# A change to a kernel

A Trainium2 kernel in raw Bass. Each change is traced through the code before it is run; then its result is given, and at the end why.

## The inputs

The reference program's inputs, by name, type and shape:

~~~text
x: float32 [1024, 512]
src: int32 [16384]
dst: int32 [16384]
L0_gnn_W: float32 [512, 512]
L0_gnn_b: float32 [512]
L0_mix_W_in: float32 [512, 512]
L0_mix_b_in: float32 [512]
L0_mix_Wq: float32 [64, 32]
L0_mix_Wk: float32 [64, 32]
L0_mix_Wv: float32 [64, 64]
L0_mix_W_out: float32 [512, 512]
L0_mix_b_out: float32 [512]
L0_ffn_gate_w: float32 [512, 16]
L0_ffn_w1: float32 [16, 512, 256]
L0_ffn_b1: float32 [16, 256]
L0_ffn_w2: float32 [16, 256, 512]
L0_ffn_b2: float32 [16, 512]
L0_ffn_sw1: float32 [512, 256]
L0_ffn_sb1: float32 [256]
L0_ffn_sw2: float32 [256, 512]
L0_ffn_sb2: float32 [512]
L1_gnn_wc: float32 [512, 512]
L1_gnn_wn: float32 [512, 512]
L1_gnn_bias: float32 [512]
L1_mix_w_qkv: float32 [512, 1536]
L1_mix_w_proj: float32 [512, 512]
L1_mix_b_proj: float32 [512]
L1_ffn_Wg: float32 [512, 64]
L1_ffn_bg: float32 [64]
L1_ffn_W1: float32 [64, 512, 256]
L1_ffn_b1: float32 [64, 256]
L1_ffn_W2: float32 [64, 256, 512]
L1_ffn_b2: float32 [64, 512]
L1_ffn_gamma: float32 [512]
L1_ffn_beta: float32 [512]
~~~

## The kernel

This version passes the check below. Parts that the changes do not touch are left out, as marked.

~~~python
from contextlib import ExitStack
import concourse.bass as bass
from concourse import mybir
ALU = mybir.AluOpType
ACT = mybir.ActivationFunctionType
AX_X = mybir.AxisListType.X
F32 = mybir.dt.float32
F32R = mybir.dt.float32r
F16 = mybir.dt.float16
BF16 = mybir.dt.bfloat16
I32 = mybir.dt.int32
U32 = mybir.dt.uint32
RMAX = bass.bass_isa.ReduceOp.max
ds = bass.ds
P = 128
N = 1024
D = 512
NE = 16384
T = N // P
K = D // P
HEADS = 8
DH = D // HEADS
SLICE = 32
GRP = 4 * P
NG = NE // GRP
SHIFT = NG * T
HID = 256
HJ = HID // P
E0 = 16
CAP = N // E0
E1 = 64
C = 80
NC = -(-N // C)
U = 4
MAXT = E1 + (2 * N - E1) // C + U
MAXT -= MAXT % U
EPS = 1e-5
EXACT = 2048
def build(nc, A, out):
    with ExitStack() as ctx:
        def sb(name, shape, dt=F32):
            return ctx.enter_context(nc.sbuf_tensor(name, shape, dt))
        def rounded(name, shape):
            return nc.alloc_sbuf_tensor_at(name, shape, F32R, offset=-(-nc.sbuf_base // 32) * 32)
# ... lines 45 to 56 left out
        def S(name):
            name = name[:-1] if name[:-1] in adds else name
            if name not in sems:
                sems[name] = ctx.enter_context(nc.semaphore(name))
            return sems[name]
        def count(name, n):
            return S(name), n + (adds[name[:-1]] * int(name[-1]) if name[:-1] in adds else 0)
        toks = [nc.dram_tensor(f"tok{L}_scratch", (N, D), F32).ap() for L in range(2)]
        accs = [nc.dram_tensor(f"acc{b}_scratch", (N, D), F32).ap() for b in range(2)]
        chosen_d = nc.dram_tensor("chosen_scratch", (2 * N, D), F32).ap()
        X = sb("X", [P, T, D])
        XN = sb("XN", [P, T, D])
        XT = sb("XT", [P, K, N])
        H_lo = rounded("H_lo", [P, T, D])
        H = sb("H", [P, T, D])
        CT = sb("CT", [P, T, N])
        AT = rounded("AT", [P, T, N])
# ... lines 74 to 76 left out
        W = sb("W", [P, 4, K, D])
        BC = sb("BC", [P, 5, D])
        BG = sb("BG", [P, E1])
# ... lines 80 to 99 left out
        BDQ = sb("BDQ", [P, 2 * SLICE])
        BDK = sb("BDK", [P, 2 * SLICE])
        BDV = sb("BDV", [P, 2 * DH])
        GW = sb("GW", [P, K, E0 + E1])
# ... lines 104 to 110 left out
        most = sb("most", [P, 2])
# ... lines 112 to 119 left out
        KV = sb("KV", [P, D])
        PR = sb("PR", [P, T, E1])
# ... lines 122 to 141 left out
        PS = ctx.enter_context(nc.psum_tensor("PS", [P, 8, 512], F32))
# ... lines 143 to 155 left out
        XM = ATf[:, 0:4096].rearrange("p (c n) -> p c n", c=K)
        V = ATf[:, 4096:8192].rearrange("p (t n) -> p t n", t=T)
        Q = B1[:, :].rearrange("p (t n) -> p t n", t=T)
        OT = B1[:, :].rearrange("p (c n) -> p c n", c=K)
        KTr = XN[:, :, :].rearrange("p a b -> p (a b)").rearrange("p (c n) -> p c n", c=K)
        QT = KTr
        KR = H
        SHT = B1[:, 0:2048].rearrange("p (j n) -> p j n", j=HJ)
        PT = B1[0:E0, 2048:3072]
        PTW = B1[0:E0, 3072:4096]
        O1 = CTf[:, 0:512].rearrange("p (t e) -> p t e", t=T)
        O2 = CTf[:, 512:1024].rearrange("p (t e) -> p t e", t=T)
        MB = CTf[:, 1024:1280].bitcast(BF16).rearrange("p (t e) -> p t e", t=T)
        SWW = CTf[:, 1280:1792].rearrange("p (t e) -> p t e", t=T)
        SL = CTf[:, 1792:2304].rearrange("p (t e) -> p t e", t=T)
        SLT = CTf[:, 2304:2816].rearrange("p (t e) -> p t e", t=T)
        SWT = CTf[0:E1, 2816:3840]
# ... lines 173 to 176 left out
        EW = [ATf[:, u * 2048:(u + 1) * 2048] for u in range(U)]
        EW1 = [w[:, 0:1024].rearrange("p (k n) -> p k n", k=K) for w in EW]
        EW2 = [w[:, 1024:2048].rearrange("p (j n) -> p j n", j=HJ) for w in EW]
        def expert_space(f, n):
            g = [f[0:n, u * D:(u + 1) * D] for u in range(U)]
            at = U * D
            gt = [f[:, at + b * K * n:at + (b + 1) * K * n].rearrange("p (k n) -> p k n", k=K) for b in range(2)]
            at += 2 * K * n
            ht = [f[:, at + b * HJ * n:at + (b + 1) * HJ * n].rearrange("p (j n) -> p j n", j=HJ) for b in range(2)]
            return g, gt, ht
# ... lines 187 to 190 left out
        YG = [CTf[:, m * 2 * D:(m + 1) * 2 * D].rearrange("p (c n) -> p c n", c=2) for m in range(T)]
        rows = CTf[0:C, 7424:7424 + 3 * MAXT].rearrange("p (a e) -> p a e", e=MAXT)
        place_ge = Hf[:, 1024:1024 + 2 * T * NC].rearrange("p (a c) -> p a c", a=2 * T)
        RB = XT[:, :, :].rearrange("p a b -> p (a b)").rearrange("p (t n) -> p t n", t=T)
        lane_hot = Hf[:, 2048:4096].rearrange("p (a n) -> p a n", a=2 * T)[:, :, 0:C]
        tile_hot = CTf[:, 4096:4096 + 2 * T * MAXT].rearrange("p (a n) -> p a n", a=2 * T)
        def norm_banks(n):
            return (4, 5, 6) if n % 2 else (0, 1, 2, 3)
# ... lines 199 to 201 left out
        def _(sp):
            def rows2(dram, q):
                return dram.rearrange("(t p) d -> p t d", p=P)[:, 2 * q:2 * q + 2, :]
# ... lines 205 to 217 left out
            sp.dma_start(cols_sm[:, 192:196], A["L0_mix_b_in"].rearrange("(c p) -> p c", p=P),
                         allow_slow_non_contiguous=True).then_inc(S("bias_in"), 16)
            sp.dma_start(cols_sm[:, 196:198], A["L0_ffn_sb1"].rearrange("(c p) -> p c", p=P),
                         allow_slow_non_contiguous=True).then_inc(S("bias_in"), 16)
            sp.wait_ge(*count("bd_zero", 3))
            for h in range(2):
                r = slice(h * DH, (h + 1) * DH)
                sp.dma_start(BDQ[r, h * SLICE:(h + 1) * SLICE], A["L0_mix_Wq"]).then_inc(S("bd_in"), 16)
                sp.dma_start(BDK[r, h * SLICE:(h + 1) * SLICE], A["L0_mix_Wk"]).then_inc(S("bd_in"), 16)
                sp.dma_start(BDV[r, h * DH:(h + 1) * DH], A["L0_mix_Wv"]).then_inc(S("bd_in"), 16)
            sp.dma_start(W[:, 2], wv(A["L0_mix_W_out"])).then_inc(S("wout_in"), 16)
            sp.dma_start(GW[:, :, 0:E0], wv(A["L0_ffn_gate_w"])).then_inc(S("gate_in"), 16)
# ... lines 230 to 243 left out
            sp.wait_ge(*count("mix_ready0", T))
            sp.dma_start(W[:, 2], qkv[:, :, 2 * D:3 * D]).then_inc(S("wv_in"), 16)
            sp.wait_ge(*count("xn_ready1", T))
            sp.dma_start(toks[0].rearrange("(t p) d -> p t d", p=P), XN[:, :, :]).then_inc(S("tok_out"), 16)
            def load0(i, u):
                e = U * i + u
                sp.dma_start(EW1[u], A["L0_ffn_w1"][ds(e, 1)].rearrange("a (k p) n -> p (a k) n", p=P)
                             ).then_inc(S(f"ew{u}_in0"), 16)
                sp.dma_start(EW2[u], A["L0_ffn_w2"][ds(e, 1)].rearrange("a (k p) n -> p (a k) n", p=P)
                             ).then_inc(S(f"ew{u}_in0"), 16)
# ... lines 254 to 263 left out
            for q in range(T // 2):
                for b, dst in enumerate((X, XN)):
                    sp.dma_start(dst[:, 2 * q:2 * q + 2, :], rows2(accs[b], q)).then_inc(S(f"x_in{q}"), 16)
            sp.wait_ge(*count("shared_ready", T))
            sp.dma_start(W[:, 0], qkv[:, :, D:2 * D]).then_inc(S("wk_in"), 16)
            sp.wait_ge(*count("h_ready1", T))
# ... lines 270 to 276 left out
            sp.wait_ge(*count("xn_ready3", T))
            sp.dma_start(toks[1].rearrange("(t p) d -> p t d", p=P), XN[:, :, :]).then_inc(S("tok_out"), 16)
            sp.wait_ge(*count("table_ready", 3))
            turns = sp.value_load(trow_i[0:1, P:P + 1], min_val=3, max_val=MAXT // U)
            def load1(i, u):
                e = sp.value_load(trow_i[0:1, ds(U * i + u, 1)], min_val=0, max_val=E1 - 1)
                sp.dma_start(EW1[u], A["L1_ffn_W1"][ds(e, 1)].rearrange("a (k p) n -> p (a k) n", p=P)
                             ).then_inc(S(f"ew{u}_in1"), 16)
                sp.dma_start(EW2[u], A["L1_ffn_W2"][ds(e, 1)].rearrange("a (k p) n -> p (a k) n", p=P)
                             ).then_inc(S(f"ew{u}_in1"), 16)
# ... lines 287 to 303 left out
        def _(pool):
# ... lines 305 to 307 left out
            pool.memset(BDK[:, :], 0.0).then_inc(S("bd_zero"), 1)
            pool.memset(BDV[:, :], 0.0).then_inc(S("bd_zero"), 1)
            pool.memset(onescol[:, :], 1.0).then_inc(S("consts"), 1)
            pool.memset(ones_b[:, :], 1.0).then_inc(S("consts"), 1)
# ... lines 312 to 323 left out
            def bias(n, row):
                for m in range(T):
                    pool.wait_ge(*count(f"xn_ready{n}", m + 1))
                    pool.tensor_tensor(X[:, m, :], X[:, m, :], BC[:, row, :], ALU.add).then_inc(S(f"x_biased{n}"), 1)
            pool.wait_ge(*count("bias_in", 16 * 8))
            bias(0, 1)
            pool.tensor_tensor(BC[:, 3, :], BC[:, 3, :], BC[:, 4, :], ALU.add).then_inc(S("biases_added"), 1)
            for m in range(T):
                pool.wait_ge(*count("h_done0", m + 1))
                pool.tensor_tensor(H[:, m, :], H[:, m, :], BC[:, 0, :], ALU.add).then_inc(S("h_biased"), 1)
            pool.wait_ge(*count("most_part", 1))
            pool.partition_all_reduce(most[:, 1:2], most[:, 0:1], P, RMAX).then_inc(S("most_all"), 1)
            pool.wait_ge(*count("most_all", 1))
            pool.tensor_copy(most_i[:, :], most[0:1, 1:2]).then_inc(S("most_ready"), 1)
            bias(1, 2)
            def gather0(i, u):
                e = U * i + u
                pool.tensor_copy(icur[0:CAP, u:u + 1], ic0[:, ds(e, 1)]).then_inc(S("icur_set"), 1)
                pool.wait_ge(*count("icur_set", e + 1))
                pool.sem_inc(S("pool_passed"))
                pool.indirect_dma_start(G0[u], None, toks[0], bass.IndirectOffsetOnAxis(ap=icur[0:CAP, u:u + 1], axis=0)
                                        ).then_inc(S(f"g{u}_in0"), 16)
            def scatter0(i, u):
                e = U * i + u
                b = u % 2
                pool.wait_ge(*count(f"scattered{b}", 16 * (U // 2 * i + u // 2)))
                pool.tensor_copy(iout[0:CAP, u:u + 1], ic0[:, ds(e, 1)]).then_inc(S("iout_set"), 1)
                pool.wait_ge(*count("iout_set", e + 1))
                pool.wait_ge(*count("ey_done0", e + 1))
                pool.sem_inc(S("pool_passed"))
                pool.indirect_dma_start(accs[b], bass.IndirectOffsetOnAxis(ap=iout[0:CAP, u:u + 1], axis=0), Y0[b], None,
                                        compute_op=ALU.add).then_inc(S(f"scattered{b}"), 16)
            pool.wait_ge(*count("ic0_ready", 1))
            pool.wait_ge(*count("tok_out", 16))
            pool.wait_ge(*count("mix_ready0", T))
            for u in range(U):
# ... lines 360 to 367 left out
            for m in range(T):
                if m == 0:
                    pool.wait_ge(*count("ey_ready0", E0))
                pool.tensor_copy(AT[:, m, :], CT[:, m, :]).then_inc(S("counts_rounded"), 1)
            pool.wait_ge(*count("biases_added", 1))
            bias(2, 3)
            pool.wait_ge(*count("late_in", 48))
            bias(3, 1)
            def gather1(i, u, first=False):
                e = U * i + u
                if not first:
                    pool.wait_ge(*count(f"g{u}_in1", 16 * i))
                    pool.wait_ge(*count("eT_ready1", e + (1 - U)))
                pool.tensor_copy(icur[0:C, u:u + 1], rows_i[:, 0, ds(e, 1)]).then_inc(S("rows_set"), 1)
                pool.wait_ge(*count("rows_set", e + 1))
                pool.sem_inc(S("pool_passed"))
                pool.indirect_dma_start(G1[u], None, toks[1], bass.IndirectOffsetOnAxis(ap=icur[0:C, u:u + 1], axis=0),
                                        bounds_check=N - 1, oob_is_err=False).then_inc(S(f"g{u}_in1"), 16)
            def scatter1(i, u):
                e = U * i + u
                pool.wait_ge(*count(f"y1_out{u}", 16 * i))
                pool.tensor_copy(iout[0:C, u:u + 1], rows_i[:, 1, ds(e, 1)]).then_inc(S("outs_set"), 1)
                pool.wait_ge(*count("outs_set", e + 1))
                pool.wait_ge(*count("ey_done1", e + 1))
                pool.sem_inc(S("pool_passed"))
                pool.indirect_dma_start(chosen_d, bass.IndirectOffsetOnAxis(ap=iout[0:C, u:u + 1], axis=0), Y1[u], None,
                                        bounds_check=2 * N - 1, oob_is_err=False).then_inc(S(f"y1_out{u}"), 16)
            pool.wait_ge(*count("rows_ready", 1))
            pool.wait_ge(*count("table_ready", 3))
            pool.wait_ge(*count("tok_out", 32))
            turns = pool.value_load(trow_i[0:1, P:P + 1], min_val=3, max_val=MAXT // U)
            for u in range(U):
# ... lines 400 to 409 left out
        def _(act):
            def norm_root(n, m):
                act.wait_ge(*count(f"var_ready{n}", m + 1))
                act.activation(sd[:, m:m + 1], mv[:, m, 1:2], ACT.Sqrt, bias=epsc[:, 0:1]).then_inc(S(f"sd_ready{n}"), 1)
            def evict_xT(n, m):
                act.wait_ge(*count(f"xT_ready{n}", m + 1))
                act.activation(XT[:, :, m * P:(m + 1) * P],
                               PS[:, norm_banks(n)[m % len(norm_banks(n))], :].rearrange("p (k n) -> p k n", k=K), ACT.Copy
                               ).then_inc(S(f"xT_done{n}"), 1)
            def norm(n, lag):
                for m in range(T + lag):
                    if m < T:
                        norm_root(n, m)
                    if m >= lag:
                        evict_xT(n, m - lag)
            act.wait_ge(*count("consts", 8))
            for k in range(K):
                act.wait_ge(*count("wT_ready", k + 1))
                act.activation(W[:, 3, k, :], PS[:, 4 + k, :], ACT.Copy).then_inc(S("wT_done"), 1)
            norm(0, 1)
            act.wait_ge(*count("grow_ready", 1))
            def evict_h(m):
                act.wait_ge(*count("h_ready0", m + 1))
                act.activation(H[:, m, :], PS[:, 4 + m % 3, :], ACT.Copy).then_inc(S("h_done0"), 1)
            start = 0
            for m in range(T):
# ... lines 436 to 470 left out
            def exp_q(L):
                for t in range(T):
                    w = HEADS * (SLICE if L == 0 else DH)
                    act.wait_ge(*count(f"q_shifted{L}", t + 1))
                    act.activation(Q[:, t, 0:w], Q[:, t, 0:w], ACT.Exp).then_inc(S(f"q_exp{L}"), 1)
            def evict_v(L):
                for m in range(T):
                    act.wait_ge(*count(f"v_ready{L}", m + 1))
                    act.activation(V[:, m, :], PS[:, 4 + m % 4, :], ACT.Copy).then_inc(S(f"v_done{L}"), 1)
            def exp_k(L, g):
                act.wait_ge(*count(f"kmax_ready{L}", g + 1))
                act.activation(KTr[:, g, :], KTr[:, g, :], ACT.Exp, bias=kmax[:, g:g + 1],
                               accum_out=ksum[:, g:g + 1]).then_inc(S(f"k_exp{L}"), 1)
            def evict_kr(L):
                w = HEADS * (SLICE if L == 0 else DH)
                per = 512 // w
                for i in range(T // per):
                    act.wait_ge(*count(f"kr_ready{L}", i + 1))
                    for j in range(per):
                        ins = act.activation(KR[:, i * per + j, 0:w], PS[:, i % 4, j * w:(j + 1) * w], ACT.Copy)
                    ins.then_inc(S(f"kr_done{L}"), 1)
            def evict_qT(L):
                for i in range(2 * (2 if L == 0 else K)):
                    act.wait_ge(*count(f"qT_ready{L}", i + 1))
                    act.activation(QT[:, i // 2, (i % 2) * 512:(i % 2 + 1) * 512], PS[:, 4 + i % 4, :], ACT.Copy
                                   ).then_inc(S(f"qT_done{L}"), 1)
            def evict_oT(L):
                for i in range(2 * K):
                    act.wait_ge(*count(f"oT_ready{L}", i + 1))
                    act.activation(OT[:, i // 2, (i % 2) * 512:(i % 2 + 1) * 512], PS[:, 4 + i % 4, :], ACT.Copy
                                   ).then_inc(S(f"oT_done{L}"), 1)
            def softmax_exp(n):
                act.wait_ge(*count(f"logit_shifted{n}", 1))
                w = (E0, E1)[n]
                act.activation(PR[:, :, 0:w], PR[:, :, 0:w], ACT.Exp).then_inc(S(f"logit_exp{n}"), 1)
            act.wait_ge(*count("bias_in", 16 * 8))
            act.wait_ge(*count("gnn_ready0", T))
            for i in range(2 * K):
                act.wait_ge(*count("xm_ready", i + 1))
                act.activation(XM[:, i // 2, (i % 2) * 512:(i % 2 + 1) * 512], PS[:, 4 + i % 4, :], ACT.Identity,
                               bias=cols_sm[:, 192 + i // 2:193 + i // 2]).then_inc(S("xm_done"), 1)
            for i in range(4):
                act.wait_ge(*count("k_ready0", i + 1))
                act.activation(KTr[:, i // 2, (i % 2) * 512:(i % 2 + 1) * 512], PS[:, i % 4, :], ACT.Copy
                               ).then_inc(S("k_done0"), 1)
            evict_v(0)
            for g in range(2):
                exp_k(0, g)
            exp_q(0)
            evict_kr(0)
            evict_qT(0)
            evict_oT(0)
            norm(1, 3)
            softmax_exp(0)
            for i in range(2 * HJ):
                act.wait_ge(*count("sh_ready", i + 1))
                act.activation(SHT[:, i // 2, (i % 2) * 512:(i % 2 + 1) * 512], PS[:, 4 + i % 4, :],
                               ACT.Gelu_apprx_tanh, bias=cols_sm[:, 196 + i // 2:197 + i // 2]
                               ).then_inc(S("sh_done"), 1)
            def expert(L, i, u, first):
                e = U * i + u
                n, gt, ht = (CAP, GT0, HT0) if L == 0 else (C, GT1, HT1)
                b = u % 2
                act.wait_ge(*count(f"eT_ready{L}", e + 1))
                if not (first and u < 2):
                    act.wait_ge(*count(f"eh_ready{L}", e - 1))
                act.activation(gt[b].rearrange("p k n -> p (k n)"), PS[:, b, 0:K * n], ACT.Copy
                               ).then_inc(S(f"eT_done{L}"), 1)
                act.wait_ge(*count(f"eh_ready{L}", e + 1))
                if not (first and u < 2):
                    act.wait_ge(*count(f"ey_ready{L}", e - 1))
                if L == 1:
                    x = act.value_load(trow_i[0:1, ds(e, 1)], min_val=0, max_val=E1 - 1)
                    bias = [cols_sm[:, ds(x + (32 + j * E1), 1)] for j in range(HJ)]
                else:
                    bias = [cols_sm[:, ds(e + j * E0, 1)] for j in range(HJ)]
                for j in range(HJ):
                    ins = act.activation(ht[b][:, j, :], PS[:, 2 + b, j * n:(j + 1) * n],
                                         ACT.Gelu_apprx_tanh if L == 0 else ACT.Relu, bias=bias[j])
                ins.then_inc(S(f"eh_done{L}"), 1)
            for u in range(U):
                expert(0, 0, u, True)
            with act.Fori(1, E0 // U) as i:
                for u in range(U):
                    expert(0, i, u, False)
            norm(2, 1)
            for m in range(T):
                act.wait_ge(*count("h_ready1", m + 1))
                act.activation(H_hi[:, m, :], PS[:, 4 + m % 4, :], ACT.Copy).then_inc(S("h1_rounded"), 1)
            for i in range(2 * K):
                act.wait_ge(*count("k_low", i + 1))
                k = KTr[:, i // 2, (i % 2) * 512:(i % 2 + 1) * 512]
                act.activation(k, k, ACT.Exp).then_inc(S("k_elu"), 1)
            evict_v(1)
            for g in range(K):
                exp_k(1, g)
            exp_q(1)
            evict_kr(1)
            evict_qT(1)
            evict_oT(1)
            norm(3, 3)
            softmax_exp(1)
            act.wait_ge(*count("swT_ready", 1))
            for h in range(2):
                act.activation(SWT[:, h * 512:(h + 1) * 512], PS[0:E1, 4 + h, :], ACT.Copy).then_inc(S("swT_done"), 1)
            for m in range(T):
                act.wait_ge(*count("rb_ready1", m + 1))
                act.activation(RB[:, m, :], PS[:, 4 + m % 4, :], ACT.Copy).then_inc(S("rb_done1"), 1)
            act.wait_ge(*count("table_ready", 3))
            turns = act.value_load(trow_i[0:1, P:P + 1], min_val=3, max_val=MAXT // U)
            for u in range(U):
                expert(1, 0, u, True)
            with act.Fori(1, turns) as i:
                for u in range(U):
# ... lines 585 to 588 left out
        def _(pe):
            def tr(bank, c0, in_, w=P):
                rows = in_.shape[0]
                return pe.transpose(PS[0:w, bank, c0:c0 + rows], in_, ident[0:rows, 0:rows])
            def transposes(n, m):
                banks = norm_banks(n)
                pe.wait_ge(*count(f"xn_ready{n}", m + 1))
                if m >= len(banks):
                    pe.wait_ge(*count(f"xT_done{n}", m + 1 - len(banks)))
                bank = banks[m % len(banks)]
                for k in range(K):
                    ins = tr(bank, k * P, XN[:, m, k * P:(k + 1) * P])
                ins.then_inc(S(f"xT_ready{n}"), 1)
            def token_rows(name, base, pairs, done, width=D, norm=None):
                def logits(m):
                    w, at = ((E0, 0), (E1, E0))[norm // 2]
                    pe.wait_ge(*count(f"xT_done{norm}", m + 1))
                    for k in range(K):
                        ins = pe.matmul(PS[:, 7, m * w:(m + 1) * w], XT[:, k, m * P:(m + 1) * P],
                                        GW[:, k, at:at + w], start=(k == 0), stop=(k == K - 1), skip_group_check=True)
                    if m == T - 1:
                        ins.then_inc(S(f"logit_ready{norm // 2}"), 1)
                if norm:
                    pe.wait_ge(*count("gate_in", 48))
                for m in range(T):
                    if m >= 4:
                        pe.wait_ge(*count(done, m - 3))
                    for n, (left, right) in enumerate(pairs):
                        ins = pe.matmul(PS[:, base + m % 4, 0:width], left[:, m * P:(m + 1) * P], right,
                                        start=(n == 0), stop=(n == len(pairs) - 1))
                    ins.then_inc(S(name), 1)
                    if norm and m >= 3:
                        transposes(norm, m - 3)
                    if norm and m >= 4:
                        logits(m - 4)
                if norm:
                    for m in range(T - 3, T):
                        transposes(norm, m)
                        logits(m - 1)
                    logits(T - 1)
# ... lines 629 to 650 left out
            def degree_parts(k):
                pe.wait_ge(*count("ct_done", 2 * (k + 1)))
                pe.wait_ge(*count("at_done", k + 1))
                for m in range(T):
                    pe.matmul(PS[:, 7, k * T + m:k * T + m + 1], AT[:, k, m * P:(m + 1) * P].bitcast(F32),
                              onescol[:, :], start=True, stop=True, skip_group_check=True)
                    ins = pe.matmul(PS[:, 7, T * T + k * T + m:T * T + k * T + m + 1], CT[:, k, m * P:(m + 1) * P],
                                    onescol[:, :], start=True, stop=True, skip_group_check=True)
                ins.then_inc(S("deg_ready"), 1)
            start = 0
            for m in range(T):
# ... lines 662 to 677 left out
                pe.matmul(banks[0], zero_b[:, 0:P], zero_b, start=False, stop=True)
                pe.matmul(banks[1], zero_b[:, 0:P], zero_b, start=False, stop=True).then_inc(S("ct_ready"), 1)
                if m >= 3:
                    pe.wait_ge(*count("h_done0", m - 2))
# ... lines 682 to 702 left out
            for i in range(2 * K):
# ... lines 704 to 707 left out
                for k in range(K):
                    ins = pe.matmul(PS[:, 4 + i % 4, :], W[:, 1, k, (i // 2) * P:(i // 2 + 1) * P],
                                    XT[:, k, (i % 2) * 512:(i % 2 + 1) * 512], start=(k == 0), stop=(k == K - 1))
                ins.then_inc(S("xm_ready"), 1)
            pe.wait_ge(*count("xm_done", 2 * K))
            pe.wait_ge(*count("bd_in", 16 * 6))
            for i in range(4):
                g, half = i // 2, i % 2
                for s in range(2):
                    ins = pe.matmul(PS[s * 64:(s + 1) * 64, i % 4, :], BDK[:, :],
                                    XM[:, 2 * g + s, half * 512:(half + 1) * 512], start=True, stop=True,
                                    skip_group_check=True)
                ins.then_inc(S("k_ready0"), 1)
            for m in range(T):
                if m >= 4:
                    pe.wait_ge(*count("v_done0", m - 3))
                for c in range(K):
                    ins = pe.matmul(PS[:, 4 + m % 4, c * P:(c + 1) * P], XM[:, c, m * P:(m + 1) * P], BDV[:, :],
                                    start=True, stop=True, skip_group_check=True)
                ins.then_inc(S("v_ready0"), 1)
            for m in range(T):
                if m == 0:
                    pe.wait_ge(*count("k_done0", 4))
                if m >= 4:
                    pe.wait_ge(*count("q_done0", m - 3))
                for c in range(K):
                    ins = pe.matmul(PS[:, m % 4, c * 64:(c + 1) * 64], XM[:, c, m * P:(m + 1) * P], BDQ[:, :],
                                    start=True, stop=True, skip_group_check=True)
                ins.then_inc(S("q_ready0"), 1)
            def attend(L):
                groups = 2 if L == 0 else K
                w = groups * P
                per = 512 // w
                pe.wait_ge(*count(f"k_exp{L}", groups))
                pe.wait_ge(*count(f"q_done{L}", T))
                for i in range(T // per):
                    if i >= 4:
                        pe.wait_ge(*count(f"kr_done{L}", i - 3))
                    for j in range(per):
                        for g in range(groups):
                            ins = tr(i % 4, j * w + g * P, KTr[:, g, (i * per + j) * P:(i * per + j + 1) * P])
                    ins.then_inc(S(f"kr_ready{L}"), 1)
                pe.wait_ge(*count(f"kr_done{L}", T // per))
                pe.wait_ge(*count(f"v_done{L}", T))
                for i in range(2 * groups):
                    g, half = i // 2, i % 2
                    pe.wait_ge(*count(f"q_soft{L}", 4 * (half + 1)))
                    if i >= 4:
                        pe.wait_ge(*count(f"qT_done{L}", i - 3))
                    for j in range(4):
                        ins = tr(4 + i % 4, j * P, Q[:, 4 * half + j, g * P:(g + 1) * P])
                    ins.then_inc(S(f"qT_ready{L}"), 1)
                vw = D // groups
                for g in range(groups):
                    for m in range(T):
                        ins = pe.matmul(PS[:, g, 0:vw], KR[:, m, g * P:(g + 1) * P],
                                        V[:, m, g * vw:(g + 1) * vw], start=(m == 0), stop=(m == T - 1))
                    ins.then_inc(S(f"kv_ready{L}"), 1)
                pe.wait_ge(*count(f"kv_done{L}", groups))
                pe.wait_ge(*count(f"qT_done{L}", 2 * groups))
                for i in range(2 * K):
                    c, half = i // 2, i % 2
                    if i >= 4:
                        pe.wait_ge(*count(f"oT_done{L}", i - 3))
                    g, at = (c // 2, (c % 2) * P) if L == 0 else (c, 0)
                    pe.matmul(PS[:, 4 + i % 4, :], KV[:, g * vw + at:g * vw + at + P], QT[:, g, half * 512:(half + 1) * 512],
                              start=True, stop=True).then_inc(S(f"oT_ready{L}"), 1)
                pe.wait_ge(*count(f"oT_done{L}", 2 * K))
            attend(0)
# ... lines 777 to 796 left out
            for m in range(T):
                if m >= 4:
                    pe.wait_ge(*count("shared_done", m - 3))
                for j in range(HJ):
                    ins = pe.matmul(PS[:, 4 + m % 4, :], SHT[:, j, m * P:(m + 1) * P], W[:, 0, 2 + j, :],
                                    start=(j == 0), stop=(j == HJ - 1))
                ins.then_inc(S("shared_ready"), 1)
            pe.wait_ge(*count("top_ready", 2))
            tr(0, 0, ixf0[:, :], CAP)
            tr(0, E0, sc0[:, :], CAP).then_inc(S("scT_ready"), 1)
            pe.wait_ge(*count("shared_done", T))
            for m in range(T):
                if m >= 4:
# ... lines 810 to 814 left out
            def expert_T(L, e, u, i):
                n, g = (CAP, G0) if L == 0 else (C, G1)
                pe.wait_ge(*count(f"g{u}_in{L}", (i + 1) * 16))
                pe.sem_inc(S("pe_passed"))
                for k in range(K):
                    ins = tr(u % 2, k * n, g[u][:, k * P:(k + 1) * P])
                ins.then_inc(S(f"eT_ready{L}"), 1)
            def expert_h(L, e, u, i):
                n, gt = (CAP, GT0) if L == 0 else (C, GT1)
                b = u % 2
                pe.wait_ge(*count(f"eT_done{L}", e + 1))
                pe.wait_ge(*count(f"ew{u}_in{L}", (i + 1) * 32))
                for j in range(HJ):
                    for k in range(K):
                        ins = pe.matmul(PS[:, 2 + b, j * n:(j + 1) * n], EW1[u][:, k, j * P:(j + 1) * P], gt[b][:, k, :],
                                        start=(k == 0), stop=(k == K - 1), skip_group_check=True)
                ins.then_inc(S(f"eh_ready{L}"), 1)
            def expert(L, i, u, first=False, last=False):
                e = U * i + u
                n, ht = (CAP, HT0) if L == 0 else (C, HT1)
                b = u % 2
                if not (last and u == U - 1):
                    expert_h(L, e + 1, (u + 1) % U, i + (u + 1) // U)
                if not (last and u >= U - 2):
                    expert_T(L, e + 2, (u + 2) % U, i + (u + 2) // U)
                pe.wait_ge(*count(f"eh_done{L}", e + 1))
                if not (first and u < 2):
                    pe.wait_ge(*count(f"ey_done{L}", e - 1))
                for j in range(HJ):
                    ins = pe.matmul(PS[0:n, 4 + b, :], ht[b][:, j, :], EW2[u][:, j, :],
                                    start=(j == 0), stop=(j == HJ - 1))
                ins.then_inc(S(f"ey_ready{L}"), 1)
            def experts_begin(L):
                expert_T(L, 0, 0, 0)
                expert_h(L, 0, 0, 0)
                expert_T(L, 1, 1, 0)
# ... lines 851 to 862 left out
            pe.wait_ge(*count("wn_in", 16))
            token_rows("h_ready1", 4, [(XT[:, k], W[:, 3, k, :]) for k in range(K)], "h_done1")
            pe.wait_ge(*count("h_done1", T))
            pe.wait_ge(*count("counts_rounded", T))
            pe.wait_ge(*count("most_ready", 1))
            most = pe.value_load(most_i[0:1, 0:1], min_val=0, max_val=NE)
            with pe.If(most <= EXACT):
                token_rows("gnn_ready1", 0, [(AT[:, k], h[:, k, :]) for k in range(T) for h in (H_hi, H_lo)],
                           "gnn_done1")
            with pe.If(most > EXACT):
                token_rows("gnn_ready1", 0, [(CT[:, k], h[:, k, :].bitcast(F32)) for k in range(T)
                                             for h in (H_hi, H_lo)], "gnn_done1")
            pe.wait_ge(*count("gnn_done1", T))
            pe.wait_ge(*count("wk_in", 16))
            for i in range(2 * K):
                c, half = i // 2, i % 2
                if i >= 4:
                    pe.wait_ge(*count("k_done1", i - 3))
                for k in range(K):
                    ins = pe.matmul(PS[:, i % 4, :], W[:, 0, k, c * P:(c + 1) * P],
                                    XT[:, k, half * 512:(half + 1) * 512], start=(k == 0), stop=(k == K - 1))
                ins.then_inc(S("k_ready1"), 1)
            pe.wait_ge(*count("wv_in", 16))
            token_rows("v_ready1", 4, [(XT[:, k], W[:, 2, k, :]) for k in range(K)], "v_done1")
            pe.wait_ge(*count("k_done1", 2 * K))
            pe.wait_ge(*count("wq_in", 16))
            token_rows("q_ready1", 0, [(XT[:, k], W[:, 1, k, :]) for k in range(K)], "q_done1")
            pe.wait_ge(*count("v_done1", T))
            attend(1)
            pe.wait_ge(*count("wc_in", 16))
            pe.wait_ge(*count("proj_in", 16))
            token_rows("mix_ready1", 0, [(XT[:, k], W[:, 3, k, :]) for k in range(K)]
                       + [(OT[:, c], W[:, 1, c, :]) for c in range(K)], "mix_done1", norm=3)
            pe.wait_ge(*count("mix_done1", T))
            pe.wait_ge(*count("xT_done3", T))
            pe.wait_ge(*count("mb_ready", 1))
            for m in range(T):
                for q in range(m + 1):
                    pe.matmul(PS[:, 1, m * E1:(m + 1) * E1], tri_b[:, :] if q == m else ones_b[:, :], MB[:, q, :],
                              start=(q == 0), stop=(q == m), skip_group_check=True)
            for q in range(T):
                ins = pe.matmul(PS[:, 2, 0:E1], ones_b[:, :], MB[:, q, :], start=(q == 0), stop=(q == T - 1))
# ... lines 905 to 936 left out
        def _(dve):
            own = [0]
            def step(ins):
                ins.then_inc(S("dve_step"), 1)
                own[0] += 1
            def settle():
                dve.wait_ge(*count("dve_step", own[0]))
            def stats(n, m, src):
                step(dve.bn_stats(st[:, m, :], src[:, m, :]))
                settle()
                dve.bn_aggr(mv[:, m, :], st[:, m, :]).then_inc(S(f"var_ready{n}"), 1)
            def inverse_root(n, m):
                dve.wait_ge(*count(f"sd_ready{n}", m + 1))
                step(dve.reciprocal(rs[:, m:m + 1], sd[:, m:m + 1]))
                settle()
            def norm(n, before):
                for m in range(T + 1):
                    if m < T:
                        before(m)
                        stats(n, m, X)
                    if m >= 1:
                        inverse_root(n, m - 1)
                        dve.tensor_scalar(XN[:, m - 1, :], X[:, m - 1, :], mv[:, m - 1, 0:1], rs[:, m - 1:m],
                                          ALU.subtract, ALU.mult).then_inc(S(f"xn_ready{n}"), 1)
            def input_tile(m):
                if m % 2 == 0:
                    dve.wait_ge(*count(f"x_in{m // 2}", 16))
            def add_mix(L, m):
                dve.wait_ge(*count(f"mix_ready{L}", m + 1))
                dve.tensor_tensor(X[:, m, :], X[:, m, :], PS[:, m % 4, :], ALU.add).then_inc(S(f"mix_done{L}"), 1)
                dve.wait_ge(*count(f"mix_done{L}", m + 1))
            def add_routed(m):
                if m % 2 == 0:
                    dve.wait_ge(*count(f"x_in{m // 2}", 48))
                step(dve.tensor_tensor(X[:, m, :], X[:, m, :], XN[:, m, :], ALU.add))
                settle()
# ... lines 973 to 1021 left out
            def adjacency(m):
                dve.wait_ge(*count("ct_done", 2 * (m + 1)))
                step(dve.tensor_scalar(AT[:, m, :], CT[:, m, :], 1.0, None, ALU.min))
                settle()
                dve.tensor_tensor(AT[:, m, m * P:(m + 1) * P], AT[:, m, m * P:(m + 1) * P].bitcast(F32), ident[:, :],
                                  ALU.max).then_inc(S("at_done"), 1)
            start = 0
            for m in range(T):
# ... lines 1030 to 1048 left out
            dve.wait_ge(*count("deg_ready", T))
            parts = PS[:, 7, 0:2 * T * T].rearrange("p (s k m) -> p s m k", s=2, k=T)
            step(dve.tensor_reduce(deg[:, :].rearrange("p (s m) -> p s m", s=2), parts, AX_X, ALU.add))
            settle()
            dve.tensor_scalar(deg[:, 0:T], deg[:, 0:T], 1e-30, None, ALU.max).then_inc(S("deg_done"), 1)
            step(dve.reciprocal(rcnt[:, :], deg[:, T:2 * T]))
            dve.wait_ge(*count("degroot_ready", 1))
            dve.reciprocal(dinv[:, :], sd[:, :]).then_inc(S("dinv_ready"), 1)
            dve.wait_ge(*count("dinv_ready", 1))
            step(dve.tensor_reduce(most[:, 0:1], CT[:, :, :].rearrange("p a b -> p (a b)"), AX_X, ALU.max))
            settle()
            dve.engine_nop().then_inc(S("most_part"), 1)
            for m in range(T):
                dve.wait_ge(*count("h_rounded", m + 1))
                dve.scalar_tensor_tensor(H_lo[:, m, :], H[:, m, :], dinv[:, m:m + 1], H_hi[:, m, :].bitcast(F32),
                                         ALU.mult, ALU.subtract).then_inc(S("h_split"), 1)
            for m in range(T):
                dve.wait_ge(*count("gnn_ready0", m + 1))
                dve.wait_ge(*count("x_biased0", m + 1))
                dve.scalar_tensor_tensor(X[:, m, :], PS[:, 4 + m % 4, :], dinv[:, m:m + 1], X[:, m, :],
                                         ALU.mult, ALU.add).then_inc(S("gnn_done0"), 1)
            def key_max(L, g):
                step(dve.tensor_reduce(kmax[:, g:g + 1], KTr[:, g, :], AX_X, ALU.max, negate=True))
                settle()
                dve.engine_nop().then_inc(S(f"kmax_ready{L}"), 1)
            def q_rows(L):
                w = SLICE if L == 0 else DH
                for m in range(T):
                    dve.wait_ge(*count(f"q_ready{L}", m + 1))
                    ps = PS[:, m % 4, 0:HEADS * w].rearrange("p (h s) -> p h s", h=HEADS)
                    q = Q[:, m, 0:HEADS * w].rearrange("p (h s) -> p h s", h=HEADS)
                    step(dve.tensor_reduce(qm[:, m, :], ps, AX_X, ALU.max))
                    settle()
                    dve.tensor_tensor(q, ps, qm[:, m, :].unsqueeze(2).to_broadcast([P, HEADS, w]), ALU.subtract
                                      ).then_inc(S(f"q_shifted{L}"), 1)
                    dve.wait_ge(*count(f"q_shifted{L}", m + 1))
                    dve.engine_nop().then_inc(S(f"q_done{L}"), 1)
            def q_soft(L):
                w = SLICE if L == 0 else DH
                for m in range(T):
                    q = Q[:, m, 0:HEADS * w].rearrange("p (h s) -> p h s", h=HEADS)
                    dve.wait_ge(*count(f"q_exp{L}", m + 1))
                    step(dve.tensor_reduce(qs[:, m, :], q, AX_X, ALU.add))
                    settle()
                    step(dve.reciprocal(qr[:, m, :], qs[:, m, :]))
                    settle()
                    dve.tensor_tensor(q, q, qr[:, m, :].unsqueeze(2).to_broadcast([P, HEADS, w]), ALU.mult
                                      ).then_inc(S(f"q_soft{L}"), 1)
# ... lines 1097 to 1120 left out
            def router_softmax(n):
# ... lines 1122 to 1125 left out
                if n == 1:
                    step(dve.tensor_tensor(pr, ps, BG[:, :].unsqueeze(1).to_broadcast([P, T, w]), ALU.add))
                    settle()
                    ps = pr
                step(dve.tensor_reduce(pm[:, :], ps, AX_X, ALU.max))
                settle()
                dve.tensor_tensor(pr, ps, pm[:, :].unsqueeze(2).to_broadcast([P, T, w]), ALU.subtract
                                  ).then_inc(S(f"logit_shifted{n}"), 1)
                dve.wait_ge(*count(f"logit_exp{n}", 1))
                step(dve.tensor_reduce(psm[:, :], pr, AX_X, ALU.add))
                settle()
                step(dve.reciprocal(pr_[:, :], psm[:, :]))
# ... lines 1138 to 1145 left out
            settle()
            for r in range(CAP // 8):
                s8 = sc0[:, r * 8:(r + 1) * 8]
                step(dve.max(s8, PTW))
                settle()
                step(dve.max_index(ix0[:, r * 8:(r + 1) * 8], s8, PTW))
                settle()
                step(dve.match_replace(PTW, s8, PTW, -1.0))
                settle()
                m = r
                dve.wait_ge(*count("x_biased1", m + 1))
                dve.wait_ge(*count("shared_ready", m + 1))
                dve.tensor_tensor(X[:, m, :], X[:, m, :], PS[:, 4 + m % 4, :], ALU.add).then_inc(S("shared_done"), 1)
            step(dve.tensor_scalar(PTW, PTW, 0.0, None, ALU.is_lt))
            dve.tensor_copy(ixf0[:, :], ix0[:, :]).then_inc(S("top_ready"), 1)
            settle()
            dve.tensor_tensor(PTW, PTW, PT, ALU.mult).then_inc(S("top_ready"), 1)
            dve.wait_ge(*count("scT_ready", 1))
            step(dve.tensor_copy(scT[:, :], PS[0:CAP, 0, 0:2 * E0]))
            settle()
            dve.tensor_copy(ic0[:, :], scT[:, 0:E0]).then_inc(S("ic0_ready"), 1)
            dve.engine_nop().then_inc(S("scT_done"), 1)
            dve.wait_ge(*count("shared_done", T))
            for m in range(T):
                dve.wait_ge(*count("rb_ready0", m + 1))
                dve.tensor_tensor(X[:, m, :], X[:, m, :], PS[:, 4 + m % 4, :], ALU.add).then_inc(S("rb_done0"), 1)
            def expert_out(L, i, u, first):
                e = U * i + u
                dve.wait_ge(*count(f"ey_ready{L}", e + 1))
                if L == 0:
                    if not (first and u < 2):
                        dve.wait_ge(*count(f"scattered{u % 2}", 16 * (U // 2 * i + u // 2)))
                    dve.tensor_scalar(Y0[u % 2], PS[0:CAP, 4 + u % 2, :], scT[:, ds(e + E0, 1)], None, ALU.mult
                                      ).then_inc(S("ey_done0"), 1)
                else:
                    if not first:
                        dve.wait_ge(*count(f"y1_out{u}", 16 * i))
                    dve.tensor_copy(Y1[u], PS[0:C, 4 + u % 2, :]).then_inc(S("ey_done1"), 1)
            for u in range(U):
                expert_out(0, 0, u, True)
            with dve.Fori(1, E0 // U) as i:
                for u in range(U):
# ... lines 1188 to 1199 left out
            for i in range(2 * K):
# ... lines 1201 to 1203 left out
                dve.wait_ge(*count("k_elu", i + 1))
                dve.scalar_tensor_tensor(k, PS[:, i % 4, :], 0.0, k, ALU.max, ALU.add).then_inc(S("k_done1"), 1)
            dve.wait_ge(*count("k_done1", 2 * K))
            for g in range(K):
# ... lines 1208 to 1250 left out
            settle()
            dve.tensor_reduce(ecol[:, :], cntb[:, 0, :], AX_X, ALU.add).then_inc(S("ecol_ready"), 1)
            step(dve.tensor_scalar(trow[:, P:P + 1], cntb[0:1, 2, E1 - 1:E1], float(U - 1), None, ALU.add))
            settle()
# ... lines 1255 to 1283 left out
            settle()
            dve.engine_nop().then_inc(S("hot_ready"), 1)
            dve.wait_ge(*count("erow_ready", 1))
            step(dve.tensor_scalar(trow[:, 0:P], PS[0:1, 3, 0:P], float(E1 - 1), None, ALU.min))
# ... lines 1288 to 1299 left out
            dve.tensor_copy(rows_i[:, 1, :], rows[:, 1, :]).then_inc(S("outs_ready"), 1)
            dve.wait_ge(*count("tok_out", 32))
            for m in range(T):
                dve.wait_ge(*count("rb_done1", m + 1))
# ... lines 1304 to 1311 left out
            def result(m):
                inverse_root(4, m)
                dve.scalar_tensor_tensor(X[:, m, :], XN[:, m, :], rs[:, m:m + 1], X[:, m, :], ALU.mult, ALU.add
                                         ).then_inc(S("out_ready"), 1)
# ... lines 1316 to 1329 left out
_INS = ['x', 'src', 'dst', 'L0_gnn_W', 'L0_gnn_b', 'L0_mix_W_in', 'L0_mix_b_in', 'L0_mix_Wq', 'L0_mix_Wk',
# ... lines 1331 to 1334 left out
def kernel(**inputs):
# ... lines 1336 to 1341 left out
    for name in _INS:
        a = _np.ascontiguousarray(inputs[name])
        arrays[f"in_{name}_dram"] = a
        aps[name] = nc.dram_tensor(f"in_{name}_dram", a.shape, _mybir.dt.from_np(a.dtype), kind="ExternalInput").ap()
    out = nc.dram_tensor("out_0_dram", (N, D), _mybir.dt.float32, kind="ExternalOutput").ap()
# ... lines 1347 to 1350 left out
~~~

## The check

Each version is built for the chip and then run in the instruction-level simulator with its race detector on. The run must end, and the outputs must be finite and agree with the reference within bounds. A version can fail by a data race, a semaphore race, a deadlock, NaN or inf, wrong values, a read of memory that it has not written, or a refusal by the build. The simulator fills memory that was never written with NaN and refuses most reads of bytes that still belong to an earlier tile. The race detector takes semaphore waits and drains, with what follows from them, as order. Queue order serves between TensorE's matmuls and transposes, except in the row-tile case below; on another engine it does not order a compute instruction's write after an earlier compute instruction's read, whatever the distance. It also counts as data races, when nothing orders them, two engines on one PSUM bank and 32-partition quadrant, reads included; two matmuls from different row tiles of one tiling mode into one bank and quadrant; and two Pool instructions in which different Q7 cores both read or both write the same 16 partitions, the cores being counted from each operand's start partition. A wait on an engine's compute instruction covers its earlier compute instructions. Most reads of SBUF or PSUM bytes last written under another tensor's name are refused, padding included.

## Change 1, to the kernel above

~~~diff
--- before.py
+++ after.py
@@ -336,6 +336,10 @@
             pool.wait_ge(*count("most_all", 1))
             pool.tensor_copy(most_i[:, :], most[0:1, 1:2]).then_inc(S("most_ready"), 1)
             bias(1, 2)
+            for m in range(T):
+                pool.wait_ge(*count("x_biased1", m + 1))
+                pool.wait_ge(*count("shared_done", m + 1))
+                pool.tensor_tensor(X[:, m, :], X[:, m, :], XN[:, m, :], ALU.add).then_inc(S("shared_added"), 1)
             def gather0(i, u):
                 e = U * i + u
                 pool.tensor_copy(icur[0:CAP, u:u + 1], ic0[:, ds(e, 1)]).then_inc(S("icur_set"), 1)
@@ -513,10 +517,10 @@
                 act.wait_ge(*count("k_ready0", i + 1))
                 act.activation(KTr[:, i // 2, (i % 2) * 512:(i % 2 + 1) * 512], PS[:, i % 4, :], ACT.Copy
                                ).then_inc(S("k_done0"), 1)
-            evict_v(0)
             for g in range(2):
                 exp_k(0, g)
             exp_q(0)
+            evict_v(0)
             evict_kr(0)
             evict_qT(0)
             evict_oT(0)
@@ -527,6 +531,10 @@
                 act.activation(SHT[:, i // 2, (i % 2) * 512:(i % 2 + 1) * 512], PS[:, 4 + i % 4, :],
                                ACT.Gelu_apprx_tanh, bias=cols_sm[:, 196 + i // 2:197 + i // 2]
                                ).then_inc(S("sh_done"), 1)
+            act.wait_ge(*count("tok_out", 16))
+            for m in range(T):
+                act.wait_ge(*count("shared_ready", m + 1))
+                act.activation(XN[:, m, :], PS[:, 4 + m % 4, :], ACT.Copy).then_inc(S("shared_done"), 1)
             def expert(L, i, u, first):
                 e = U * i + u
                 n, gt, ht = (CAP, GT0, HT0) if L == 0 else (C, GT1, HT1)
@@ -561,10 +569,10 @@
                 act.wait_ge(*count("k_low", i + 1))
                 k = KTr[:, i // 2, (i % 2) * 512:(i % 2 + 1) * 512]
                 act.activation(k, k, ACT.Exp).then_inc(S("k_elu"), 1)
-            evict_v(1)
             for g in range(K):
                 exp_k(1, g)
             exp_q(1)
+            evict_v(1)
             evict_kr(1)
             evict_qT(1)
             evict_oT(1)
@@ -719,13 +727,6 @@
                                     skip_group_check=True)
                 ins.then_inc(S("k_ready0"), 1)
             for m in range(T):
-                if m >= 4:
-                    pe.wait_ge(*count("v_done0", m - 3))
-                for c in range(K):
-                    ins = pe.matmul(PS[:, 4 + m % 4, c * P:(c + 1) * P], XM[:, c, m * P:(m + 1) * P], BDV[:, :],
-                                    start=True, stop=True, skip_group_check=True)
-                ins.then_inc(S("v_ready0"), 1)
-            for m in range(T):
                 if m == 0:
                     pe.wait_ge(*count("k_done0", 4))
                 if m >= 4:
@@ -734,6 +735,13 @@
                     ins = pe.matmul(PS[:, m % 4, c * 64:(c + 1) * 64], XM[:, c, m * P:(m + 1) * P], BDQ[:, :],
                                     start=True, stop=True, skip_group_check=True)
                 ins.then_inc(S("q_ready0"), 1)
+            for m in range(T):
+                if m >= 4:
+                    pe.wait_ge(*count("v_done0", m - 3))
+                for c in range(K):
+                    ins = pe.matmul(PS[:, 4 + m % 4, c * P:(c + 1) * P], XM[:, c, m * P:(m + 1) * P], BDV[:, :],
+                                    start=True, stop=True, skip_group_check=True)
+                ins.then_inc(S("v_ready0"), 1)
             def attend(L):
                 groups = 2 if L == 0 else K
                 w = groups * P
@@ -882,12 +890,11 @@
                     ins = pe.matmul(PS[:, i % 4, :], W[:, 0, k, c * P:(c + 1) * P],
                                     XT[:, k, half * 512:(half + 1) * 512], start=(k == 0), stop=(k == K - 1))
                 ins.then_inc(S("k_ready1"), 1)
-            pe.wait_ge(*count("wv_in", 16))
-            token_rows("v_ready1", 4, [(XT[:, k], W[:, 2, k, :]) for k in range(K)], "v_done1")
             pe.wait_ge(*count("k_done1", 2 * K))
             pe.wait_ge(*count("wq_in", 16))
             token_rows("q_ready1", 0, [(XT[:, k], W[:, 1, k, :]) for k in range(K)], "q_done1")
-            pe.wait_ge(*count("v_done1", T))
+            pe.wait_ge(*count("wv_in", 16))
+            token_rows("v_ready1", 4, [(XT[:, k], W[:, 2, k, :]) for k in range(K)], "v_done1")
             attend(1)
             pe.wait_ge(*count("wc_in", 16))
             pe.wait_ge(*count("proj_in", 16))
@@ -1055,9 +1062,6 @@
             dve.wait_ge(*count("degroot_ready", 1))
             dve.reciprocal(dinv[:, :], sd[:, :]).then_inc(S("dinv_ready"), 1)
             dve.wait_ge(*count("dinv_ready", 1))
-            step(dve.tensor_reduce(most[:, 0:1], CT[:, :, :].rearrange("p a b -> p (a b)"), AX_X, ALU.max))
-            settle()
-            dve.engine_nop().then_inc(S("most_part"), 1)
             for m in range(T):
                 dve.wait_ge(*count("h_rounded", m + 1))
                 dve.scalar_tensor_tensor(H_lo[:, m, :], H[:, m, :], dinv[:, m:m + 1], H_hi[:, m, :].bitcast(F32),
@@ -1067,6 +1071,9 @@
                 dve.wait_ge(*count("x_biased0", m + 1))
                 dve.scalar_tensor_tensor(X[:, m, :], PS[:, 4 + m % 4, :], dinv[:, m:m + 1], X[:, m, :],
                                          ALU.mult, ALU.add).then_inc(S("gnn_done0"), 1)
+            step(dve.tensor_reduce(most[:, 0:1], CT[:, :, :].rearrange("p a b -> p (a b)"), AX_X, ALU.max))
+            settle()
+            dve.engine_nop().then_inc(S("most_part"), 1)
             def key_max(L, g):
                 step(dve.tensor_reduce(kmax[:, g:g + 1], KTr[:, g, :], AX_X, ALU.max, negate=True))
                 settle()
@@ -1152,10 +1159,6 @@
                 settle()
                 step(dve.match_replace(PTW, s8, PTW, -1.0))
                 settle()
-                m = r
-                dve.wait_ge(*count("x_biased1", m + 1))
-                dve.wait_ge(*count("shared_ready", m + 1))
-                dve.tensor_tensor(X[:, m, :], X[:, m, :], PS[:, 4 + m % 4, :], ALU.add).then_inc(S("shared_done"), 1)
             step(dve.tensor_scalar(PTW, PTW, 0.0, None, ALU.is_lt))
             dve.tensor_copy(ixf0[:, :], ix0[:, :]).then_inc(S("top_ready"), 1)
             settle()
@@ -1165,7 +1168,7 @@
             settle()
             dve.tensor_copy(ic0[:, :], scT[:, 0:E0]).then_inc(S("ic0_ready"), 1)
             dve.engine_nop().then_inc(S("scT_done"), 1)
-            dve.wait_ge(*count("shared_done", T))
+            dve.wait_ge(*count("shared_added", T))
             for m in range(T):
                 dve.wait_ge(*count("rb_ready0", m + 1))
                 dve.tensor_tensor(X[:, m, :], X[:, m, :], PS[:, 4 + m % 4, :], ALU.add).then_inc(S("rb_done0"), 1)
~~~

### Trace

1. Hunks, in order.
 - Pool gains eight adds `X += XN`. They wait on `x_biased1` and `shared_done`, and raise `shared_added`.
 - ACT: `evict_v(0)` moves after `exp_q(0)`.
 - ACT gains `tok_out` 16 and eight copies of banks 4+m%4 into XN, raising `shared_done`.
 - ACT: `evict_v(1)` moves after `exp_q(1)`.
 - PE: the layer-0 V loop moves after the Q loop.
 - PE: the layer-1 V rows move after the Q rows, and a `v_done1` wait goes.
 - DVE: the `most` reduction moves after the `gnn_done0` loop.
 - DVE: the shared add leaves the top-k loop, with its `x_biased1` and `shared_ready` waits.
 - DVE: the wait before the `rb_ready0` loop becomes `shared_added`, T.

2. Pool add, operands. X and XN are SBUF fp32 tiles [128, 512], so no PSUM operand reaches Pool. ACT reads PSUM and writes fp32 SBUF, which is legal. Does Pool read its own bias write safely? For m=0 it waits `x_biased1` ≥ 1, for m=4 ≥ 5, for m=7 ≥ 8, each raised by the bias add of that tile. `bias` waits `xn_ready1` m+1, so DVE's writes of X and its normalising reads are covered.

3. ACT writing XN. Who still uses XN? DVE wrote it with `xn_ready1`. SP waits `xn_ready1` T and then stores all of XN to `toks[0]`, and ACT waits `tok_out` 16. The Trainium skill's DMA page says the full increment of 16 means all data landed, so that read is over. PE's transposes read XN and raise `xT_ready1`; `norm(1, 3)` earlier on ACT waits that count to 8. QT, which aliases XN in layer 0, was read before `oT_ready0`, long before. XN is free at this point.

4. Could `tok_out` 16 be met by the second store? That store follows `xn_ready3`, which needs ACT far beyond this wait. The first store is the only one in flight.

5. Bank traffic of the shared rows. PE m=0..3 writes banks 4..7. For m=4, PE waits `shared_done` 1, now raised by ACT's copy out of bank 4. For m=7 it waits 4, the copy from bank 7. After the scT transposes PE waits `shared_done` T before the rb matmuls, so ACT's reads precede them. Bank 7 held the logits that DVE reads. ACT waited `logit_shifted0` in `softmax_exp(0)`, and in the printed code the n=0 `ps` is last read by the subtract that raises it. Part of `router_softmax` is left out. DVE is no longer a reader of banks 4–7 until `rb_ready0`.

6. Does removing DVE's `x_biased1` and `shared_ready` waits expose X? In the top-k loop DVE now touches only `sc0`, `ix0` and `PTW`. Its next X write waits `shared_added` 8, Pool's last add; a wait on that covers the earlier ones. `CAP // 8` is 8, equal to T, so the old loop added all eight tiles and the new ones do the same. The order remains (X + bias) + shared, hence identical values.

7. Deadlock around the new chain. Pool waits on ACT's `shared_done`. ACT waits on `tok_out` (SP after `mix_ready0` and `xn_ready1`) and `shared_ready` (PE). PE's shared rows need SHT, evicted by ACT before the copies. Neither depends on Pool's later `gather0`. DVE's `scT_ready` needs PE past `shared_ready` 8, hence ACT's copies of tiles 0..3 at least, which do not need DVE's top-k. ACT enters `expert(0,...)` only after its copies, and the first gathers need `ic0_ready` from DVE. No cycle.

8. Later writes over XN. SP loads `accs[1]` into XN for `x_in`; the lines just before are left out. Pool's XN reads precede `shared_added`, then DVE `rb_done0`, then `ey_done0` in DVE order, which the scatters await. Expert staging buffers are assigned in left-out lines. Whether any lies in XN cannot be read off; `gather0` follows the new adds on Pool and `ic0_ready`, but that alone would not complete the last XN read.

9. Layer-0 Q before V. PE writes K to banks 0..3, waits `k_done0` 4, writes Q there, and from m=4 waits `q_done0` 1..4. DVE's `q_rows` needs no V. ACT now does `exp_k`, needing `kmax_ready0`, then `exp_q`, needing `q_shifted0` 1..8, all fed by Q matmuls that PE issues before V. Then V m=0..3 fills banks 4..7, whose XM evictions were awaited by `xm_done` 8. For m=4 PE waits `v_done0` 1 from ACT after `exp_q(0)`. That is reachable, since all `q_ready0` are already raised. With the old order of ACT and the new order of PE, ACT would sit on V; both were swapped together.

10. XM stays readable for the late V matmuls. The EW loads over AT come in SP's stream after `mix_ready0` T and `xn_ready1`, which follow attention. ACT writes V at ATf 4096:8192, disjoint from XM at 0:4096, after `gnn_ready0` T.

11. Layer 1. PE waits `k_done1` 8, writes Q to banks 0..3, then V to 4..7. Banks 4..7 were last used by h rows, and `h_done1` T was awaited. Is the removed `v_done1` T needed? `attend` first transposes into banks 0..3 under `q_done1` T, and waits `v_done1` T before touching banks 4..7 or reading V. Within V rows m=4 waits `v_done1` 1; ACT's `exp_q(1)` waits only on Q work issued earlier. The SP weight reloads at 270 to 276 are left out, so whether one reuses W[:, 2] or XT on `q_ready1` is not shown. XT is read again with W[:, 3] for mix, so it survives.

12. `most` after the gnn loop. It reads CT, which Pool still copies to AT for layer 1, so it is intact. Pool waits `most_part` only after `h_biased` and `bias(0, 1)`, so DVE's gnn loop (`x_biased0`, `gnn_ready0`) is not held by it. `bias(1, 2)` comes later than the reduction in any case. `settle()` before the nop keeps the result complete for Pool. `most_ready` reaches PE only in layer 1.

13. Weighing. The riskiest access is ACT's write to XN, closed by `act.wait_ge(*count("tok_out", 16))` and the earlier `xT_ready1` waits. Next is Pool's update of X against DVE, closed by `shared_added`. The remaining exposure is unseen: the staging aliases and SP reloads. The printed lines forecast a pass.

Verdict before the run: it passes the check (chance of passing: 87 in 100).

### Result

The version passed the check.

## Why change 1 passed

A near version failed with a data race:

~~~text
RaceCondition: Single-core race (core 0)
READ(X) without proper synchronization with prior op WRITE(X) which is Pool instruction #44, but this READ is only synchronized with Pool instructions through #41.
Prior Instruction I-436 :  PL TensorTensor wait:S[xn_ready]>=9 out=[dt.float32@X_set:[[4096, 128], [1, 512]]] in=[dt.float32@X_set:[[4096, 128], [1, 512]], dt.float32@BC_set+1024:[[2560, 128], [1, 512]]] op=AluOpType.add  update:S[x_biased]++1
Current Instruction I-452 :  PL TensorTensor wait:S[shared_done]>=1 out=[dt.float32@X_set:[[4096, 128], [1, 512]]] in=[dt.float32@X_set:[[4096, 128], [1, 512]], dt.float32@XN_set:[[4096, 128], [1, 512]]] op=AluOpType.add  update:S[shared_added]++1
~~~

From that version to this one:

~~~diff
--- before.py
+++ after.py
@@ -338,4 +338,5 @@
             bias(1, 2)
             for m in range(T):
+                pool.wait_ge(*count("x_biased1", m + 1))
                 pool.wait_ge(*count("shared_done", m + 1))
                 pool.tensor_tensor(X[:, m, :], X[:, m, :], XN[:, m, :], ALU.add).then_inc(S("shared_added"), 1)
~~~

The easiest break is Pool reading its own result. `bias(1, 2)` writes `X[:, m, :]`, and the new loop later reads the same tile on the same queue. The line that keeps it right is `pool.wait_ge(*count("x_biased1", m + 1))`, the only line by which the near version differs.

Without it, the message pairs I-436 (`xn_ready` >= 9, that is 8 + 1, the layer-0 `bias(1, 2)` add of tile 0, raising `x_biased`) with I-452 (`shared_done` >= 1, reading that X tile). The read is synchronized only through Pool instruction #41, while the write is #44. `shared_done` comes from ACT's copy and proves nothing about that bias add.

The deciding rule comes from the message: a later Pool instruction's read of an earlier one's output needs a wait or an explicit drain, and queue position gives none. The Trainium skill's GPSIMD page says that Pool completion does not hold back the next instruction, but its stale-read case is between different cores. Both X operands here start at partition 0, so the harm on a chip is not shown. In the kernel before the change, DVE made the add behind its own `x_biased1` wait.

ACT's overwrite of XN is held by `tok_out` 16 and the `xT_ready1` waits.

The trace in hindsight. The forecast was right. Step 2 decided it: it asked whether Pool reads its own bias write safely and closed that with `x_biased1` at 1, 5 and 8, the very wait whose absence fails the near version. 

Step 13 ranked the XN overwrite first and named only `shared_added` for X, so it left out the line that the near run proves necessary; that is a ranking, with step 2 standing.

Steps 5, 8 and 11 rested partly on left-out lines: part of `router_softmax`, the expert staging buffers, and the SP reloads. The pass settles those doubts for the checker. It settles nothing about the chip.

To carry over. When an add moves onto the Pool queue behind another Pool instruction that writes the same tile, check for a wait or an explicit drain that covers that writer, such as a wait on its own semaphore; a wait on another engine's copy does not cover it unless the waits and drains ahead of that copy, with what follows from them, cover that writer.
